# A change to a kernel

A Trainium2 kernel in raw Bass. Each change is traced through the code before it is run; then its result is given, and at the end why.

## The inputs

From the reference program:

~~~python
kernel_name = 'mk_recurrent_d2_jaxref_r8_56ee85'
~~~

The reference program's inputs, by name, type and shape:

~~~text
L0_attn_x: float32 [4, 1024, 128]
L0_attn_Wq: float32 [128, 128]
L0_attn_Wk: float32 [128, 128]
L0_attn_Wv: float32 [128, 128]
L0_attn_Wproj: float32 [128, 128]
L0_attn_lq1: float32 [8]
L0_attn_lk1: float32 [8]
L0_attn_lq2: float32 [8]
L0_attn_lk2: float32 [8]
L0_ffn_w_gate: float32 [352, 128]
L0_ffn_w_up: float32 [352, 128]
L0_ffn_w_down: float32 [128, 352]
L1_attn_Wq: float32 [128, 128]
L1_attn_Wk: float32 [128, 128]
L1_attn_Wv: float32 [128, 128]
L1_attn_Wo: float32 [128, 128]
L1_attn_norm_const: float32 [1, 16, 1, 1]
L1_ffn_wg: float32 [8, 128]
L1_ffn_w1: float32 [8, 256, 128]
L1_ffn_w3: float32 [8, 256, 128]
L1_ffn_w2: float32 [8, 128, 256]
~~~

## The kernel

This version passes the check below. Parts that the changes do not touch are left out, as marked.

~~~python
import math
from contextlib import ExitStack, contextmanager
import numpy as np
import concourse.bass as bass
from concourse import mybir
F32 = mybir.dt.float32
F16 = mybir.dt.float16
U32 = mybir.dt.uint32
ALU = mybir.AluOpType
ACT = mybir.ActivationFunctionType
AX = mybir.AxisListType
ds = bass.ds
P = 128
BATCH, T, C = 4, 1024, 128
# ... lines 15 to 20 left out
HD = 8
# ... lines 22 to 31 left out
EXPERTS, EI = 8, 256
# ... lines 33 to 38 left out
BODY = 6
TRIO = BODY // 2
BODIES = -(-((BATCH * 2 * T + EXPERTS * (P - 1)) // P) // BODY)
# ... lines 42 to 45 left out
LISTS = (0, HELD * BODY, BODIES * BODY)
# ... lines 47 to 64 left out
def once(eng, sem, count):
    if not (isinstance(count, int) and count <= 0):
        eng.wait_ge(sem, count)
# ... lines 68 to 75 left out
        def sem(name):
            sems.append(nc.alloc_semaphore(name=f"{label}_{name}"))
            return sems[-1]
# ... lines 79 to 85 left out
def project_phase(nc, io, m):
    with phase(nc, "project") as (sb, bank, sem), ExitStack() as ctx:
# ... lines 88 to 103 left out
        fp4_amax, fp4_scale, fp4_inverse = (sb(f"fp4_{n}", FP4 // BLK) for n in ("amax", "scale", "inverse"))
# ... lines 105 to 126 left out
        summed, rooted, rrms_made = (sem(n) for n in ("summed", "rooted", "rrms_made"))
# ... lines 128 to 134 left out
        part = [[x.rearrange("p (h s d) -> p h s d", s=4, d=HD) for x in pair] for pair in parts]
        rot_h = [x.rearrange("p (h d) -> p h d", d=HD) for x in rot]
        def rope(half, at):
            r = m.rope[:, half * GT * HD:(half + 1) * GT * HD].rearrange("p (t k) -> p t k", k=HD)
            return bcast(r[:, :, at:at + HD // 2], 2, 2 * HQK)
        def halves(x):
            return x.rearrange("p (t n d) -> p t n d", t=GT, d=HD // 2)
        def run(eng, body, after=lambda u: None):
# ... lines 143 to 160 left out
        def _(dve):
            def body(a, b, c, d):
                if c:
# ... lines 164 to 167 left out
                    nc.vector.tensor_tensor(halves(qcos), halves(qkn), rope(odd, 0), ALU.mult)
                    nc.vector.tensor_tensor(halves(qsin), halves(qkn), rope(odd, HD // 2), ALU.mult).then_inc(turned, 1)
                if a:
                    g, odd = a
                    once(dve, normed, g)
# ... lines 173 to 185 left out
                if c:
                    g, odd = c
                    dve.wait_ge(turned, g + 1)
                    once(dve, k_low, g)
# ... lines 190 to 196 left out
                if a:
# ... lines 198 to 201 left out
                    once(dve, xn_saved[odd], (g - odd) * 8)
                    once(dve, x_turned, g - 1)
# ... lines 204 to 207 left out
                if b:
                    g, odd = b
                    dve.wait_ge(squared, 2 * g + 2)
                    nc.vector.tensor_reduce(ssum, sq.rearrange("p (n d) -> p n d", d=HD), AX.X, ALU.add).then_inc(summed, 1)
                if b:
# ... lines 213 to 216 left out
                    for h in range(2):
                        dve.wait_ge(v_kept[h], g + 1)
                        tiles = slice(h * GT // 2, (h + 1) * GT // 2)
# ... lines 220 to 319 left out
        def _(act):
# ... lines 321 to 324 left out
            def body(a, b, c, d):
# ... lines 326 to 330 left out
                if b:
                    g, odd = b
                    for h in range(2):
                        act.wait_ge(qkv_made[h], g + 1)
                        tiles = slice(h * GT // 2, (h + 1) * GT // 2)
# ... lines 336 to 345 left out
                if b:
                    g, odd = b
                    act.wait_ge(summed, g + 1)
                    nc.scalar.activation(sroot, ssum, ACT.Sqrt, bias=m.eps_rms[:, 0:1], scale=1.0 / HD).then_inc(rooted, 1)
# ... lines 350 to 353 left out
                if d and not c:
# ... lines 355 to 359 left out
                    nc.scalar.activation(m.norm_div, norm_sig, ACT.Exp, scale=-math.log(T))
# ... lines 361 to 376 left out
            def after(u):
                if u == GROUPS - 2:
                    act.wait_ge(small_in, 16 * 5)
                    nc.scalar.activation(norm_exp, m.norm_in, ACT.Exp, scale=-1.0).then_inc(norm_raised, 1)
# ... lines 381 to 383 left out
        def _(pe):
# ... lines 385 to 387 left out
            def turn_quads(group, quads):
                g, odd = group
                for q in quads:
                    if q >= 2:
                        pe.wait_ge(qk_kept[q - 2], g + 1)
                    else:
                        once(pe, qk_kept[q + 2], g)
# ... lines 395 to 399 left out
            def body(a, b, c, d):
                if b:
# ... lines 402 to 405 left out
                    for h in range(2):
                        once(pe, half_normed[h], g)
                        once(pe, v_kept[h], g)
# ... lines 409 to 419 left out
                if a:
# ... lines 421 to 424 left out
                    once(pe, xt_kept, g)
# ... lines 426 to 443 left out
            def turn_weights(j):
                at = 0
                for src, rows, cols in jobs[j]:
                    ins = nc.tensor.transpose(ps_of[j][0:cols, at:at + rows], src, m.ident[0:rows, 0:rows])
                    at += rows
# ... lines 449 to 451 left out
def chunk_units():
    units = []
    for qc in range(NQC):
        def seg(j, at=0):
            off = max(0, j * P - qc * QC)
            return j, off, at, QC - off
# ... lines 458 to 462 left out
NU = len(UNITS)
LAST = [max(u for u, unit in enumerate(UNITS) if unit[0] == qc) for qc in range(NQC)]
FP4_PARTS = 7
def fp4_part(nc, dve, part, src, buf, out, floor, steps, count):
    amax, scale, inverse, power = buf
# ... lines 468 to 472 left out
    if part == 1:
        nc.vector.tensor_scalar(scale, amax, -1.0 / 6.0, -floor, ALU.mult, ALU.min).then_inc(steps[6], 1)
        dve.wait_ge(steps[6], count)
        return nc.vector.reciprocal(inverse, scale).then_inc(steps[1], 1)
# ... lines 477 to 488 left out
    return nc.vector.tensor_tensor(outb, outb, bcast(scale, 2, BLK), ALU.mult)
HEAD_SCALE = 1.0 / (2 * HD * (1.0 - LAMBDA_INIT) ** 2)
# ... lines 491 to 497 left out
def attention_phase(nc, io, m):
    with phase(nc, "attend") as (sb, bank, sem), ExitStack() as ctx:
# ... lines 500 to 513 left out
        x_buf = [sb(f"xq_{n}", GN // BLK) for n in ("amax", "scale", "inverse")] + [sb("xq_power", GN)]
        th, h, hq = sb("gate_tanh", INNER), sb("hidden", INNER), sb("hq", INNER)
        h_buf = [sb(f"hq_{n}", INNER // BLK) for n in ("amax", "scale", "inverse")] + [sb("hq_power", INNER)]
        hq_t = sb("hq_t", 3 * P)
        ty = sb("down_tanh", P)
        AO, NH = 2 * KB * RB, 2 * KB * RB // (2 * HD)
# ... lines 520 to 541 left out
        hq_made, h_turned, h_kept, down_made, ty_made, g_made = (
            sem(n) for n in ("hq_made", "h_turned", "h_kept", "down_made", "ty_made", "g_made"))
# ... lines 544 to 591 left out
        def _(pool):
# ... lines 593 to 600 left out
            def mask(it, k):
                slot, u = divmod(k, NU)
                for pair in range(2):
                    pool.wait_ge(exp_made[u][pair], 2 * it + slot + 1)
                    pool.sem_inc(mask_go, 1)
                    for _, _, at, _ in UNITS[u][1]:
                        edge = probs(k, pair)[:, :, at:at + P]
# ... lines 608 to 610 left out
            def square_heads(it):
                once(pool, head_var_made, it)
# ... lines 613 to 615 left out
            def quad(it, slot, last=False, heads_of=None):
                for u, (qc, segs) in enumerate(UNITS):
                    k = slot * NU + u
                    if u == 3 and not last:
                        once(pool, pv_made[NU - 1], 2 * it + slot)
# ... lines 621 to 647 left out
        def _(act):
            def exp(it, k, pair):
# ... lines 650 to 653 left out
                else:
                    once(act, pv_made[NU + u - PROBS // 2], 2 * it + slot)
                width = sum(seg[3] for seg in UNITS[u][1])
                scores = buffer("scores", k, pair).rearrange("p (s c) -> p s c", c=QC)
                nc.scalar.activation(probs(k, pair)[:, :, 0:width], scores[:, :, 0:width], ACT.Exp,
                                     scale=HD ** -0.5).then_inc(exp_made[u][pair], 1)
            def first_heads_dev(n):
                act.wait_ge(head_var_made, 2)
                once(act, first_rec_made, n)
                nc.scalar.activation(first_dev, m.head_var[:, 0:2 * NH], ACT.Sqrt, bias=m.eps_head[:, 0:1],
                                     scale=HEAD_SCALE).then_inc(first_dev_made, 1)
            def place(it, n):
                k, tick = divmod(n, 4)
                if (i := at_tile(n, GATE, 0)) is not None:
                    act.wait_ge(gate_made, 4 * it + i + 1)
                    nc.scalar.activation(th, buffer("gate", i)[:, 0:INNER], ACT.Tanh, scale=0.5).then_inc(th_made, 1)
                if k < STEPS and tick in (1, 3):
                    exp(it, k, tick // 2)
                if (i := at_tile(n, DOWN + 1, 0)) is not None:
                    act.wait_ge(down_made, 4 * it + i + 1)
                    nc.scalar.activation(ty, ps_f[:, 0:P], ACT.Tanh, scale=0.25).then_inc(ty_made, 1)
# ... lines 675 to 678 left out
        def _(dve):
# ... lines 680 to 695 left out
            def place(it, n):
                for slot in range(2):
                    for qc in range(NQC):
                        last = slot * NU + LAST[qc]
                        if n == 4 * (last + LAG) + 2:
                            dve.wait_ge(pv_made[LAST[qc]], 2 * it + slot + 1)
                            nc.vector.transpose(o_t[qc], ps_o).then_inc(o_kept[qc], 1)
                if n == 1:
                    dve.wait_ge(x_turned, it + 1)
                    once(dve, up_made, 4 * it)
# ... lines 706 to 725 left out
                if (i := at_tile(n, DOWN + 1, 2)) is not None:
                    dve.wait_ge(ty_made, 4 * it + i + 1)
                    nc.vector.scalar_tensor_tensor(out=m.g0[:, ds(it * GN + i * P, P)], in0=ty, scalar=1.0, in1=ps_f[:, 0:P],
# ... lines 729 to 753 left out
        def _(pe):
            def wait_free(it, *use):
# ... lines 756 to 762 left out
                elif user[0] == "gate":
                    once(pe, h_made, 4 * it + user[1] + 1)
                else:
                    once(pe, exp_made[user[1] % NU][user[2]], 2 * it + user[1] // NU + 1)
# ... lines 767 to 776 left out
            def scores(it, k, pair):
# ... lines 778 to 781 left out
                if u == 0:
                    once(pe, qk_staged[slot], 16 * it)
                wait_free(it, "scores", k, pair)
                dst = buffer("scores", k, pair)
                for j, off, at, cols in segs:
                    for s in range(2):
                        rows = slice(RB * (2 * pair + s), RB * (2 * pair + s + 1))
                        ins = nc.tensor.matmul(dst[:, s * QC + at:s * QC + at + cols], qk[rows, T + j * P:T + (j + 1) * P],
                                               qk[rows, qc * QC + off:(qc + 1) * QC], start=True, stop=True)
                ins.then_inc(s_made[u][pair], 1)
            def values(it, k):
# ... lines 793 to 796 left out
                if segs[0][0] == 0:
                    if qc >= 1:
                        pe.wait_ge(o_kept[qc - 1], 2 * it + slot + 1)
                    else:
                        once(pe, o_kept[NQC - 1], 2 * it + slot)
# ... lines 802 to 805 left out
                for j, off, at, cols in segs:
                    for s in range(QUADS):
                        ins = nc.tensor.matmul(ps_o[RB * s:RB * (s + 1), off:QC], v4[slot][:, j, s],
                                               probs(k, s // 2)[:, s % 2, at:at + cols],
                                               start=j == 0, stop=u in LAST and (j, off, at, cols) == segs[-1])
# ... lines 811 to 819 left out
            def turn_hidden(it, i):
                pe.wait_ge(hq_made, 4 * it + i + 1)
                once(pe, g_made, 4 * it + i)
# ... lines 823 to 872 left out
def linear_stage(nc, io, m, sb, bank, sem):
    HT = 2
    QKV = TB // HT
    NH = TB * HEADS0
# ... lines 877 to 893 left out
    before, earlier = sb("tokens_before", P), sb("parts_before", PARTS_OF * PARTS_OF)
# ... lines 895 to 897 left out
    tile_sel, tile_exp = sb("tile_select", 2 * PARTS_OF), sb("tile_expert", BODIES * BODY)
# ... lines 899 to 906 left out
    digit, word, carry = sb("digit", BODIES * BODY), sb("body_word", BODIES), sb("carried_word", BODIES)
    after = sb("next_expert", BODIES, U32)
# ... lines 909 to 943 left out
    def run(eng, turn):
        for u in range(BATCH):
            turn(u, heads=u + 2 < BATCH, tokens=u + 1 < BATCH, result=u >= 1)
    def bank_pair(part):
        return c4[:, (part % 2) * HT:(part % 2 + 1) * HT]
    def sync(sp):
# ... lines 950 to 953 left out
        for u in range(BATCH):
            for h in range(2):
                sp.wait_ge(normed[h], u + 1)
            once(sp, end_normed, u)
            once(sp, row_copied, 16 * u)
            sp.dma_start(rows[1][:, u * TB:(u + 1) * TB, 0:C],
                         rows[0][:, u * TB:(u + 1) * TB, 0:C]).then_inc(row_copied, 16)
    def vector(dve):
        def head_rstd(u):
            dve.wait_ge(hdev_made, 1)
            at = slice(u * NH, (u + 1) * NH)
            nc.vector.reciprocal(hrstd[:, at], hdev[:, at]).then_inc(hrstd_made, 1)
        def turn_heads(u):
            dve.wait_ge(head_normed, u)
            once(dve, proj_made, u)
# ... lines 969 to 975 left out
        def first_stat():
            for h in range(2):
                dve.wait_ge(proj_half if h == 0 else proj_made, 1)
                cols = slice(h * T // 2, (h + 1) * T // 2)
# ... lines 980 to 1003 left out
        def norm_terms(u):
            dve.wait_ge(sdev_made, u + 1)
            once(dve, normed[1], u)
# ... lines 1007 to 1033 left out
        def second_choice(u):
# ... lines 1035 to 1037 left out
            once(dve, rank_made, u)
# ... lines 1039 to 1042 left out
        def norm_qk(u, part):
# ... lines 1044 to 1046 left out
            if part == 0:
                once(dve, q_turned, u)
# ... lines 1049 to 1113 left out
        def place_tiles(g):
            at, width = slice(LISTS[g], LISTS[g + 1]), LISTS[g + 1] - LISTS[g]
# ... lines 1116 to 1121 left out
            nc.vector.scalar_tensor_tensor(out=tile_exp[:, at], in0=off, scalar=-16.0, in1=codes,
                                           op0=ALU.mult, op1=ALU.add)
            nc.vector.scalar_tensor_tensor(out=m.tile_place[:, at], in0=off, scalar=float(LISTS[g]),
# ... lines 1125 to 1130 left out
        def spell_words(g):
            lo, hi = LISTS[g] // BODY, LISTS[g + 1] // BODY
            at = slice(LISTS[g], LISTS[g + 1])
            word_step(nc.vector.scalar_tensor_tensor(out=tile_exp[:, at], in0=tile_exp[:, at], scalar=EXPERTS - 1.0, in1=digit[:, at],
# ... lines 1135 to 1138 left out
        def spell_bodies(g):
            lo, hi = LISTS[g] // BODY, LISTS[g + 1] // BODY
            one, last = max(lo, 1), max(lo - 1, 0)
# ... lines 1142 to 1145 left out
            word_step(nc.vector.tensor_copy(after[:, last:hi - 1], by_body[:, last + 1:hi, 0]), g, 5)
            word_step(nc.vector.tensor_scalar(after[:, last:hi - 1], after[:, last:hi - 1], 3 * (BODY + 2), None,
                                              ALU.logical_shift_left), g, 6)
            nc.vector.tensor_tensor(m.body_experts[:, last:hi - 1], m.body_experts[:, last:hi - 1], after[:, last:hi - 1],
# ... lines 1150 to 1197 left out
        def turn(u, heads=True, tokens=True, result=True):
# ... lines 1199 to 1205 left out
            if tokens:
                gate(u + 1)
            norm_sums(u, 1)
            if not tokens:
# ... lines 1210 to 1215 left out
            if tokens:
                stat(u + 1)
            if not tokens:
                place_tiles(0)
            norm_qk(u, 2)
            if tokens:
                norm_terms(u + 1)
            norm_sums(u, 3)
            if not tokens:
# ... lines 1225 to 1228 left out
            if tokens:
# ... lines 1230 to 1237 left out
    def gpsimd(pool):
# ... lines 1239 to 1264 left out
        def turn(u, heads=True, tokens=True, result=True):
# ... lines 1266 to 1274 left out
    def scalar(act):
# ... lines 1276 to 1279 left out
        def norm(u):
            act.wait_ge(shift_made, u + 1)
            for h in range(2 if u else 1):
                for j in half(h)[:TB if h == 0 else TB // 2 - SHARE]:
                    ins = nc.scalar.activation(token(u * TB + j), m.x[:, u * T + j * P:u * T + (j + 1) * P], ACT.Identity,
                                               bias=shift[:, j:j + 1], scale=rstd[:, j:j + 1])
                ins.then_inc(normed[h], 1)
        def keep_x(u, h):
            cols = slice(h * T // 2, (h + 1) * T // 2)
            act.wait_ge(x_turned[h], u + 1)
            nc.scalar.activation(xt[:, cols], ps_f[:, cols], ACT.Copy).then_inc(xt_kept[h], 1)
        def square_qk(u, part):
# ... lines 1292 to 1294 left out
            else:
                once(act, nsum_made[QKV - 1], u)
# ... lines 1297 to 1309 left out
        def keep_s(u):
            act.wait_ge(s_made, u + 1)
            nc.scalar.activation(batch(m.s1, u), ps_b, ACT.Copy).then_inc(s_kept, 1)
        nc.scalar.activation(hdev, m.head_var, ACT.Sqrt, bias=m.eps_head[:, 0:1],
                             scale=HEAD_SCALE).then_inc(hdev_made, 1)
        dev(0), norm(0), keep_x(0, 0), keep_x(0, 1), square_qk(0, 0), root_qk(0, 0)
        def turn(u, heads=True, tokens=True, result=True):
# ... lines 1317 to 1322 left out
            if tokens:
                dev(u + 1)
            square_qk(u, 3)
            if tokens:
                norm(u + 1)
            root_qk(u, 3)
            if tokens:
# ... lines 1330 to 1335 left out
        def last(what):
# ... lines 1337 to 1343 left out
        nc.scalar.activation(warm, m.eps_ln, ACT.Silu)
        return last
    def tensor(pe):
# ... lines 1347 to 1349 left out
        def project(u):
            once(pe, y_turned, u)
            once(pe, route, routed(u - 1, 0))
# ... lines 1353 to 1358 left out
        def turn_x(u):
            for h in range(2):
# ... lines 1361 to 1364 left out
                if h == 1:
                    once(pe, end_normed, u)
# ... lines 1367 to 1378 left out
        def project_qkv(u, part):
            if part >= 2:
                pe.wait_ge(qk_normed[part - 2], u + 1)
            else:
                once(pe, qk_normed[QKV + part - 2], u)
# ... lines 1384 to 1388 left out
        def count_ranks(u):
# ... lines 1390 to 1393 left out
            once(pe, s_kept, u)
            rank = ps_b[:, 512:512 + LG + EXPERTS]
            nc.tensor.matmul(rank, before16, hot, start=True, stop=False)
            for j in range(1, TB + 1):
                ins = nc.tensor.matmul(rank[:, j * EXPERTS:LG + EXPERTS], ones16, hot[:, 0:LG + EXPERTS - j * EXPERTS],
                                       start=False, stop=j == TB)
            ins.then_inc(rank_made, 1)
        def multiply_kv(u, part):
            if part == QKV - 2 and u + 1 < BATCH:
                pe.wait_ge(gated, u + 2)
                stay_awake(6)
            pe.wait_ge(qk_normed[part], u + 1)
            pe.wait_ge(v_kept[part], u + 1)
            if part == 0:
                once(pe, s_kept, u)
            for j in range(part * HT, (part + 1) * HT):
                ins = nc.tensor.matmul(ps_b[:, 0:P], v[:, j * P:(j + 1) * P], qk_tile[:, j, C:2 * C],
                                       start=j == 0, stop=j == TB - 1)
            if part == QKV - 1:
                ins.then_inc(kv_made, 1)
        def turn_q(u):
            pe.wait_ge(kvo_kept, u + 1)
            pe.wait_ge(route, routed(u, 13))
            for j in range(TB):
                ins = nc.tensor.transpose(ps_b[:, j * P:(j + 1) * P], qk_tile[:, j, 0:C], m.ident)
            ins.then_inc(q_turned, 1)
        def multiply_kvo(u):
            pe.wait_ge(kv_masked, u + 1)
            nc.tensor.matmul(ps_b[:, P:2 * P], kv, m.att_w[:, 7 * P:8 * P], start=True, stop=True).then_inc(kvo_made, 1)
        def attend(u):
            pe.wait_ge(qt_kept, u + 1)
            for j in range(TB):
                ins = nc.tensor.matmul(ps_b[:, j * P:(j + 1) * P], q_t[:, j * P:(j + 1) * P], kvo, start=True, stop=True)
            ins.then_inc(s_made, 1)
        project(0)
        for _ in range(24):
            nc.tensor.matmul(ps_b[:, 512:512 + P], m.ident, m.ident, start=True, stop=True)
        turn_x(0)
        route_logits(0), project_qkv(0, 0)
        def turn(u, heads=True, tokens=True, result=True):
            if tokens:
                project(u + 1)
            project_qkv(u, 1)
            if result:
                attend(u - 1)
            project_qkv(u, 2)
            count_ranks(u)
            project_qkv(u, 3)
            for part in range(QKV - 1):
                multiply_kv(u, part)
            if tokens:
                turn_x(u + 1)
                route_logits(u + 1)
            multiply_kv(u, QKV - 1)
            if tokens:
                project_qkv(u + 1, 0)
                stay_awake(2)
                multiply_kvo(u)
                stay_awake(3)
                turn_q(u)
        def last(what):
            if what == "multiplied":
                multiply_kvo(FIRST)
            if what == "turned":
                turn_q(FIRST)
            if what == "attended":
                attend(FIRST)
        run(pe, turn)
        return last
    stage = Memory()
    stage.sync, stage.vector, stage.gpsimd, stage.scalar, stage.tensor = sync, vector, gpsimd, scalar, tensor
    stage.lists_made, stage.words_made, stage.scattered, stage.w_loaded, stage.s_kept = (
        lists_made, words_made, scattered, w_loaded, s_kept)
    stage.wide = [*y, prod]
    stage.long = [qk, xt, v]
    stage.banks = [ps_c[:, i * 512:(i + 1) * 512] for i in range(4)] + [ps_f[:, 512:], ps_f[:, 0:512], ps_b[:, 0:512], ps_b[:, 512:]]
    return stage
def expert_stage(nc, io, out, m, L, sb, bank, sem):
    SB, APART = BODY, 2
    TT = 4
# ... lines 1474 to 1480 stand in the diff
    _, silu, act_e, y_out = (cut(x, 0, (3, EI)) if n == 3 else cut(x, 0, (2, TRIO * P)) for x, n in zip(L.wide, (3, 3, 3, 2)))
    w_now = cut(m.y_t, 0, (2, 2 * EI)) + cut(m.att_w, 0, (1, 2 * EI))
    x_t = cut(L.wide[2], 3 * EI, (2, P)) + cut(L.wide[3], 2 * TRIO * P, (1, P))
    goal, spare = sb("goal", BODIES * BODY, U32), sb("spare_row", BODY, U32)
    goal_now = [sb(f"goal_now{i}", TRIO, U32) for i in range(2)]
    y_in = cut(m.ao, 0, (LINE, 2 * TT * P))
    y_sum = cut(L.long[0], 0, (LINE, TT * P))
    ty = cut(L.long[1], 0, (LINE // 2, TT * P)) + cut(L.long[2], 0, (LINE // 2, TT * P))
    res = cut(m.g0, 0, (HANDS, TT * P))
    ps_h, ps_x = L.banks[0:3], L.banks[3:5]
    ps_y = L.banks[5:7]
    spare_made = sem("spare_made")
    share_made, weight_made = ([sem(f"{n}{i}") for i in range(2)] for n in ("share_made", "weight_made"))
    x_loaded = [sem(f"x_loaded{i}") for i in range(2)]
    x_turned = [sem(f"x_turned{i}") for i in range(SB)]
    xt_kept, w_kept, h_made, silu_made, a_made, y_made, y_kept = (
        sem(n) for n in (
            "xt_kept", "w_kept", "h_made", "silu_made", "a_made", "y_made", "y_kept"))
    goal_kept, goal_set, y_sent = ([sem(f"{n}{i}") for i in range(2)] for n in ("goal_kept", "goal_set", "y_sent"))
    res_made = [sem(f"res_made{k}") for k in range(HANDS)]
    y_loaded, summed, ty_made, scaled, stored = (
# ... lines 1502 to 1507 stand in the diff
    x_tile = lambda s: x_in[s // TRIO][:, s % TRIO * ROW:s % TRIO * ROW + C]
    choice = lambda k, w: y_in[k % LINE].rearrange("p (t w c) -> p t w c", w=2, c=C)[:, :, w]
    tile = lambda x, k, j: x[k % LINE][:, j * P:(j + 1) * P]
    tokens = lambda x, k: x[:, k * TT * P:(k + 1) * TT * P]
    def nth(b, s):
        return SB * b + s + 1
    def experts(eng, b):
        word = eng.value_load(m.body_experts[0:1, ds(b, 1)], min_val=0, max_val=EXPERTS ** (SB + 3) - 1)
        known = {}
        def expert(i):
            if i not in known:
                known[i] = (word >> (3 * i)) & (EXPERTS - 1)
            return known[i]
        return expert
    def run(eng, pairs, rest, apart=1, listed=HELD - 1, known=lambda: None):
        pairs(0, first=True)
        for b in range(1, apart):
            pairs(b)
        if apart < listed:
            with eng.Fori(apart, listed) as b:
                pairs(b)
        known()
        with eng.Fori(listed, BODIES - AMID) as b:
            pairs(b)
        for n in range(AMID):
            b = BODIES - AMID + n
            pairs(b, end=b == BODIES - 1, part=n)
        rest(BODIES - 1)
# ... lines 1536 to 1542 stand in the diff
                places = [sp.value_load(m.tile_place[0:1, ds(BODY * (b + 1) + s, 1)], min_val=0, max_val=PLACES - 1)
                          for s in range(TRIO * i, TRIO * i + TRIO)]
                sp.wait_ge(x_turned[TRIO * i + TRIO - 1], b + 1)
                sp.wait_ge(goal_kept[i], b + 1)
                sp.wait_ge(share_made[i], b + 1)
                for j in range(TRIO):
                    copy_tile(sp, m, TRIO * i + j, places[j]).then_inc(x_loaded[i], 16)
        def load_y(k):
            once(sp, summed[k % LINE], k // LINE)
            sp.dma_start(by_tile(y_in[k % LINE]), y_v[:, 2 * k * TT:2 * (k + 1) * TT]).then_inc(y_loaded[k % LINE], 16)
        def store(k):
            sp.wait_ge(res_made[k], 1)
            sp.dma_start(out_v[:, k * TT:(k + 1) * TT], by_tile(res[k])).then_inc(stored[k % LINE], 16)
        OLD = SEEN // BODY
        def rows_of(u):
            sp.wait_ge(L.scattered[u], 16 * 2 * TB)
        for u in range(EARLIER):
            rows_of(u)
        sp.wait_ge(L.lists_made, 1)
        for s in range(BODY):
            load_tile(sp, m, s, s).then_inc(x_loaded[s // TRIO], 16)
        load_next(0)
        with sp.Fori(1, HELD - 1) as b:
            load_next(b)
        sp.wait_ge(L.lists_made, 2)
        rows_of(EARLIER)
        with sp.Fori(HELD - 1, WHOLE // 2 - 1) as b:
            load_next(b)
        load_next(WHOLE // 2 - 1, of=(0,))
        rows_of(FIRST)
        load_next(WHOLE // 2 - 1, of=(1,))
        with sp.Fori(WHOLE // 2, OLD + 1) as b:
            load_next(b)
        load_next(OLD + 1, of=(0,))
        for i in range(2):
            sp.wait_ge(y_sent[i], 16 * TRIO * ((-(-SEEN // TRIO) + 1 - i) // 2))
        load_y(0), load_y(1)
        load_next(OLD + 1, of=(1,))
        load_y(2), load_y(3)
        load_y(4), load_y(5)
# ... lines 1583 to 1596 stand in the diff
        def send(b, i):
            pool.wait_ge(goal_set[i], b + 1)
            for j in range(TRIO):
                pool.wait_ge(y_kept, nth(b, TRIO * i + j))
# ... lines 1601 to 1609 stand in the diff
            for i in range(2):
                n = 2 * b + i
                scatter_rows(pool, m, later[n * len(later) // (2 * EARLY):(n + 1) * len(later) // (2 * EARLY)], L.scattered[FIRST])
                send(b, i)
# ... lines 1614 to 1624 stand in the diff
            dve.wait_ge(silu_made, nth(b, s))
            nc.vector.tensor_tensor(act_e[c], silu[c], ps_h[c][:, EI:2 * EI], ALU.mult).then_inc(a_made, 1)
        def keep_goal(b, i):
            dve.wait_ge(x_loaded[i], 16 * TRIO * (b + 1))
            nc.vector.tensor_tensor(goal[:, ds(BODY * b + TRIO * i, TRIO)],
                                    x_in[i].bitcast(U32).rearrange("p (j c) -> p j c", c=ROW)[:, :, C],
                                    spare[:, TRIO * i:TRIO * (i + 1)], ALU.max).then_inc(goal_kept[i], 1)
        def weigh(b, i):
            dve.wait_ge(share_made[i], b + 1)
            nc.vector.tensor_scalar(weight[i], share[i], 1.0, None, ALU.add).then_inc(weight_made[i], 1)
        def keep_y(b, s):
            dve.wait_ge(y_made, nth(b, s))
            if s % TRIO == 0:
                i = s // TRIO
                once(dve, y_sent[i], 16 * TRIO * b)
                dve.wait_ge(goal_kept[i], b + 1)
                nc.vector.tensor_tensor(goal_now[i], goal[:, ds(BODY * b + TRIO * i, TRIO)], spare[:, TRIO * i:TRIO * (i + 1)],
                                        ALU.max).then_inc(goal_set[i], 1)
            dve.wait_ge(weight_made[s // TRIO], b + 1)
            nc.vector.tensor_scalar(y_out[s // TRIO][:, s % TRIO * P:(s % TRIO + 1) * P], ps_y[s % 2][:, 0:P],
                                    weight[s // TRIO][:, s % TRIO:s % TRIO + 1], None, ALU.mult).then_inc(y_kept, 1)
        def sum_choices(k):
            dve.wait_ge(y_loaded[k % LINE], 16 * (k // LINE + 1))
            nc.vector.tensor_tensor(by_tile(y_sum[k % LINE]), choice(k, 0), choice(k, 1), ALU.add).then_inc(summed[k % LINE], 1)
# ... lines 1649 to 1657 stand in the diff
                    keep_goal(b, s // TRIO)
                activate(b, s)
                if isinstance(b, int) and b < APART:
                    list_rest(b, s)
                if s % TRIO == 1:
                    weigh(b, s // TRIO)
                if s >= 2:
                    keep_y(b, s - 2)
                elif not first:
                    keep_y(b - 1, SB + s - 2)
                if (k := hand_at(part, s, 4)) is not None:
                    sum_choices(k)
                if (k := hand_at(part, s, 6)) is not None and k < 2 * AMID - 1:
                    finish(k)
        def rest(b):
# ... lines 1673 to 1681 stand in the diff
        def keep_x(b, s):
            act.wait_ge(x_turned[s], b + 1)
            nc.scalar.activation(x_t[s % 3], ps_x[s % 2][:, 0:P], ACT.Copy).then_inc(xt_kept, 1)
        def keep_w(b, s, expert):
            once(act, h_made, nth(b, s - 3))
            nc.scalar.activation(w_now[s % 3], m.w13[:, ds(expert * (2 * EI), 2 * EI)], ACT.Copy).then_inc(w_kept, 1)
        def share_out(b, i):
            act.wait_ge(x_loaded[i], 16 * TRIO * (b + 1))
            once(act, weight_made[i], b)
            nc.scalar.activation(share[i], x_in[i].rearrange("p (j c) -> p j c", c=ROW)[:, :, C + 1], ACT.Tanh,
                                 scale=0.5).then_inc(share_made[i], 1)
        def gate(k):
            act.wait_ge(summed[k % LINE], k // LINE + 1)
            nc.scalar.activation(ty[k % LINE], y_sum[k % LINE], ACT.Silu, scale=0.5).then_inc(ty_made[k % LINE], 1)
        def pairs(b, first=False, end=False, part=None):
            expert = experts(act, b)
            for s in range(SB):
                if s % TRIO == 0:
                    share_out(b, s // TRIO)
                act.wait_ge(h_made, nth(b, s))
                nc.scalar.activation(silu[s % 3], ps_h[s % 3][:, 0:EI], ACT.Silu).then_inc(silu_made, 1)
                if s + 2 < SB:
                    keep_x(b, s + 2)
                elif not end:
                    keep_x(b + 1, s + 2 - SB)
                if s + 3 < SB:
                    keep_w(b, s + 3, expert(s + 5))
                elif not end:
                    if s + 3 == SB:
                        ahead = experts(act, b + 1)
                    keep_w(b + 1, s + 3 - SB, ahead(s + 5 - SB))
                if first and s == 0:
                    last("turned")
                if first and s == 1:
                    last("kept")
# ... lines 1717 to 1724 stand in the diff
        act.wait_ge(L.words_made, WORD_STEPS)
        first = experts(act, 0)
        keep_w(0, 0, first(2))
        last("multiplied")
        for s in range(1, 3):
            keep_w(0, s, first(s + 2))
        run(act, pairs, rest, listed=HELD - 2, known=lambda: act.wait_ge(L.words_made, 2 * WORD_STEPS))
    def tensor(pe, last):
        def turn_x(b, s):
            if s % TRIO == 0:
                pe.wait_ge(x_loaded[s // TRIO], 16 * TRIO * (b + 1))
            once(pe, xt_kept, nth(b, s - 2))
            nc.tensor.transpose(ps_x[s % 2][:, 0:P], x_tile(s), m.ident).then_inc(x_turned[s], 1)
        def up(b, s):
            pe.wait_ge(xt_kept, nth(b, s))
            pe.wait_ge(w_kept, nth(b, s))
            once(pe, a_made, nth(b, s - 3))
            for f in range(4):
                ins = nc.tensor.matmul(ps_h[s % 3][:, f * P:(f + 1) * P], w_now[s % 3][:, f * P:(f + 1) * P], x_t[s % 3],
                                       start=True, stop=True)
            ins.then_inc(h_made, 1)
        def down(b, s, expert):
            pe.wait_ge(a_made, nth(b, s))
            once(pe, y_kept, nth(b, s - 2))
            for c in range(2):
                ins = nc.tensor.matmul(ps_y[s % 2][:, 0:P], act_e[s % 3][:, c * P:(c + 1) * P],
                                       m.w2[:, ds(expert * EI + c * P, P)], start=c == 0, stop=c == 1)
            ins.then_inc(y_made, 1)
        def pairs(b, first=False, end=False, part=None):
            expert = experts(pe, b)
            for s in range(SB):
                if s >= 1:
                    up(b, s)
                if s + 2 < SB:
                    turn_x(b, s + 2)
                elif not end:
                    turn_x(b + 1, s + 2 - SB)
                if first and s == 0:
                    last("turned")
                if first and s == 1:
                    last("attended")
                if first and s == 3:
                    pe.wait_ge(L.s_kept, BATCH)
                if s >= 2:
                    down(b, s - 2, expert(s))
                elif not first:
                    down(b - 1, SB + s - 2, expert(s))
            if not end:
                up(b + 1, 0)
        def rest(b):
            expert = experts(pe, b)
            for s in (SB - 2, SB - 1):
                down(b, s, expert(s + 2))
        for s in range(2):
            turn_x(0, s)
        last("multiplied")
        up(0, 0)
        pe.wait_ge(L.w_loaded, 32)
        pe.wait_ge(L.words_made, WORD_STEPS)
        run(pe, pairs, rest, known=lambda: pe.wait_ge(L.words_made, 2 * WORD_STEPS))
    stage = Memory()
    stage.sync, stage.vector, stage.gpsimd, stage.scalar, stage.tensor = sync, vector, gpsimd, scalar, tensor
    stage.prepare = prepare
    return stage
def routed_phase(nc, io, out, m):
    with phase(nc, "routed") as (sb, bank, sem), ExitStack() as ctx:
        def named(make, stage):
            return lambda name, *rest: make(f"{stage}_{name}", *rest)
        L = linear_stage(nc, io, m, *(named(f, "linear") for f in (sb, bank, sem)))
        E = expert_stage(nc, io, out, m, L, *(named(f, "expert") for f in (sb, bank, sem)))
        block = ctx.enter_context(nc.Block())
        @block.sync
        def _(sp):
            L.sync(sp)
            E.sync(sp)
        @block.vector
        def _(dve):
            list_rest = L.vector(dve)
            E.vector(dve, list_rest)
        @block.gpsimd
# ... lines 1805 to 1809 left out
        def _(act):
            last = L.scalar(act)
            E.scalar(act, last)
        @block.tensor
        def _(pe):
            last = L.tensor(pe)
            E.tensor(pe, last)
def build(nc, io, out):
    with ExitStack() as ctx:
# ... lines 1819 to 1841 left out
        m.s1 = sb("attn1_out", BATCH * T)
        m.rows = [sb(f"rows{c}", TILES * ROW) for c in range(2)]
        m.slot_index = [[sb(f"slot_index{u}_{c}", TB, U32) for c in range(2)] for u in range(BATCH)]
        m.tile_place = sb("tile_place", BODIES * BODY, U32)
        m.x_pairs = [sb(f"x_pairs{i}", TRIO * ROW) for i in range(2)]
        m.body_experts = sb("body_experts", BODIES, U32)
# ... lines 1848 to 1883 left out
~~~

## The check

Each version is built for the chip and then run in the instruction-level simulator with its race detector on. The run must end, and the outputs must be finite and agree with the reference within bounds. A version can fail by a data race, a semaphore race, a deadlock, NaN or inf, wrong values, a read of memory that it has not written, or a refusal by the build. The simulator fills memory that was never written with NaN and refuses most reads of bytes that still belong to an earlier tile. The race detector takes semaphore waits and drains, with what follows from them, as order. Queue order serves between TensorE's matmuls and transposes, except in the row-tile case below; on another engine it does not order a compute instruction's write after an earlier compute instruction's read, whatever the distance. It also counts as data races, when nothing orders them, two engines on one PSUM bank and 32-partition quadrant, reads included; two matmuls from different row tiles of one tiling mode into one bank and quadrant; and two Pool instructions in which different Q7 cores both read or both write the same 16 partitions, the cores being counted from each operand's start partition. A wait on an engine's compute instruction covers its earlier compute instructions. Most reads of SBUF or PSUM bytes last written under another tensor's name are refused, padding included.

## Change 1, to the kernel above

~~~diff
--- before.py
+++ after.py
@@ -1474,7 +1474,7 @@
     HANDS, LINE = TILES // TT, 4
     AMID = 2
     EARLY = WHOLE * TRIO // BODY - 1
-    ADDED = 3
+    HALVED = HANDS - 2
     share, weight = ([sb(f"{n}{i}", TRIO) for i in range(2)] for n in ("share", "weight"))
     x_in = m.x_pairs
     cut = lambda x, at, n: [x[:, at + i * n[1]:at + (i + 1) * n[1]] for i in range(n[0])]
@@ -1502,6 +1502,7 @@
         [sem(f"{n}{k}") for k in range(LINE)] for n in (
             "y_loaded", "summed", "ty_made", "scaled", "stored"))
     send_go = sem("send_go")
+    half_loaded = [sem(f"half_loaded{n}") for n in range(4)]
     y_v = m.outputs[SPARE:SPARE + 2 * BATCH * T].rearrange("(n p) c -> p n c", p=P)
     out_v = out.rearrange("b (t p) c -> p (b t) c", p=P)
     by_tile = lambda x: x.rearrange("p (t c) -> p t c", c=C)
@@ -1536,7 +1537,7 @@
     def hand_at(part, s, late):
         k, rest = divmod(BODY * part + s - late, 2) if part is not None else (-1, 0)
         return k if rest == 0 and 0 <= k < 2 * AMID else None
-    ends = range(2 * AMID, HANDS)
+    halves = lambda h: slice(h * TT // 2, (h + 1) * TT // 2)
     def sync(sp):
         def load_next(b, of=(0, 1)):
             for i in of:
@@ -1583,14 +1584,26 @@
         store(0), store(1)
         for i in range(2):
             sp.wait_ge(y_sent[i], 16 * TRIO * BODIES)
-        load_y(6), load_y(7)
-        for k in range(2, HANDS):
+        for k in range(HALVED, HANDS):
+            once(sp, summed[k % LINE], k // LINE)
+            for h in range(2):
+                at = 2 * k * TT + h * TT
+                sp.dma_start(by_tile(y_in[k % LINE])[:, h * TT:(h + 1) * TT], y_v[:, at:at + TT]).then_inc(half_loaded[2 * (k - HALVED) + h], 16)
+        for k in range(2, HALVED):
             store(k)
+        for k in range(HALVED, HANDS):
+            for h in range(2):
+                at = k * TT + h * TT // 2
+                sp.wait_ge(res_made[k], h + 1)
+                sp.dma_start(out_v[:, at:at + TT // 2], by_tile(res[k])[:, halves(h)]).then_inc(stored[k % LINE], 16)
         for i in range(2):
             sp.wait_ge(x_loaded[i], 16 * TRIO * BODIES)
         for k in range(LINE):
-            sp.wait_ge(y_loaded[k], 16 * HANDS // LINE)
-            sp.wait_ge(stored[k], 16 * HANDS // LINE)
+            late = k + LINE >= HALVED
+            sp.wait_ge(y_loaded[k], 16 * (HANDS // LINE - late))
+            sp.wait_ge(stored[k], 16 * (HANDS // LINE + late))
+        for loaded in half_loaded:
+            sp.wait_ge(loaded, 16)
     def prepare(pool):
         nc.gpsimd.iota(spare, pattern=[[P, BODY]], base=0, channel_multiplier=1).then_inc(spare_made, 1)
     def gpsimd(pool):
@@ -1601,9 +1614,6 @@
                 pool.sem_inc(send_go, 1)
                 pool.indirect_dma_start(m.outputs, bass.IndirectOffsetOnAxis(goal_now[i][:, j:j + 1], 0),
                                         y_out[i][:, j * P:(j + 1) * P], None).then_inc(y_sent[i], 16)
-        def add_x(k):
-            pool.wait_ge(scaled[k % LINE], k // LINE + 1)
-            nc.gpsimd.tensor_tensor(res[k], res[k], tokens(m.x, k), ALU.add).then_inc(res_made[k], 1)
         scatter_rows(pool, m, [(FIRST * TB + j, c) for j in range(SOON) for c in range(2)], L.scattered[FIRST])
         later = [(t, c) for t in range(FIRST * TB + SOON, TILES) for c in range(2)]
         for b in range(EARLY):
@@ -1614,11 +1624,8 @@
         with pool.Fori(EARLY, BODIES - 1) as b:
             for i in range(2):
                 send(b, i)
-        add_x(0)
-        send(BODIES - 1, 0)
-        add_x(1)
-        send(BODIES - 1, 1)
-        add_x(2)
+        for i in range(2):
+            send(BODIES - 1, i)
     def vector(dve, list_rest):
         def activate(b, s):
             c = s % 3
@@ -1649,9 +1656,18 @@
         def finish(k):
             dve.wait_ge(ty_made[k % LINE], k // LINE + 1)
             nc.vector.tensor_tensor(res[k], ty[k % LINE], tokens(m.s1, k), ALU.mult).then_inc(scaled[k % LINE], 1)
-            if k >= ADDED:
-                dve.wait_ge(scaled[k % LINE], k // LINE + 1)
-                nc.vector.tensor_tensor(res[k], res[k], tokens(m.x, k), ALU.add).then_inc(res_made[k], 1)
+            dve.wait_ge(scaled[k % LINE], k // LINE + 1)
+            nc.vector.tensor_tensor(res[k], res[k], tokens(m.x, k), ALU.add).then_inc(res_made[k], 1)
+        def sum_half(k, h):
+            dve.wait_ge(half_loaded[2 * (k - HALVED) + h], 16)
+            nc.vector.tensor_tensor(by_tile(y_sum[k % LINE])[:, halves(h)], choice(k, 0)[:, halves(h)], choice(k, 1)[:, halves(h)],
+                                    ALU.add).then_inc(summed[k % LINE], 1)
+        def finish_half(k, h):
+            at = slice(h * TT * P // 2, (h + 1) * TT * P // 2)
+            dve.wait_ge(ty_made[k % LINE], k // LINE + 1 + h)
+            nc.vector.tensor_tensor(res[k][:, at], ty[k % LINE][:, at], tokens(m.s1, k)[:, at], ALU.mult).then_inc(scaled[k % LINE], 1)
+            dve.wait_ge(scaled[k % LINE], k // LINE + 1 + h)
+            nc.vector.tensor_tensor(res[k][:, at], res[k][:, at], tokens(m.x, k)[:, at], ALU.add).then_inc(res_made[k], 1)
         def pairs(b, first=False, end=False, part=None):
             for s in range(SB):
                 if s % TRIO == 0:
@@ -1673,9 +1689,16 @@
             for s in (SB - 2, SB - 1):
                 keep_y(b, s)
             finish(2 * AMID - 1)
-            for k in ends[::2]:
+            for k in range(2 * AMID, HALVED, 2):
                 sum_choices(k), sum_choices(k + 1)
                 finish(k), finish(k + 1)
+            for k in range(HALVED, HANDS):
+                for h in range(2):
+                    sum_half(k, h)
+                    if (k, h) != (HALVED, 0):
+                        last, part = (k, 0) if h else (k - 1, 1)
+                        finish_half(last, part)
+            finish_half(HANDS - 1, 1)
         dve.wait_ge(spare_made, 1)
         run(dve, pairs, rest, apart=APART)
     def scalar(act, last):
@@ -1717,8 +1740,13 @@
                 if (k := hand_at(part, s, 5)) is not None:
                     gate(k)
         def rest(b):
-            for k in ends[::2]:
+            for k in range(2 * AMID, HALVED, 2):
                 gate(k), gate(k + 1)
+            for k in range(HALVED, HANDS):
+                for h in range(2):
+                    at = slice(h * TT * P // 2, (h + 1) * TT * P // 2)
+                    act.wait_ge(summed[k % LINE], k // LINE + 1 + h)
+                    nc.scalar.activation(ty[k % LINE][:, at], y_sum[k % LINE][:, at], ACT.Silu, scale=0.5).then_inc(ty_made[k % LINE], 1)
         for s in range(2):
             keep_x(0, s)
         act.wait_ge(L.w_loaded, 32)
~~~

### Trace

1. The hunks in order.
- Constants: `ADDED = 3` goes, `HALVED = HANDS - 2` comes.
- Four semaphores `half_loaded0..3` are added.
- `ends` is replaced by `halves(h)`, a slice of `TT // 2` tiles.
- SP: hands `HALVED..HANDS-1` load in two DMAs each into `y_in[k % LINE]` and store in two DMAs each from `res[k]`; the closing counts on `y_loaded`, `stored` and `half_loaded` change.
- Pool: `add_x` and its three calls go.
- DVE: `finish` always does the add on `res[k]`; `sum_half` and `finish_half` are new, and `rest` is reordered over `y_sum`, `ty`, `res`.
- ACT: `rest` runs the last hands as half-width Silu from `y_sum` to `ty`.

2. Constants. `TT = 4`, `LINE = 4`, `AMID = 2`. The line for `TILES` is left out. The removed `load_y(6), load_y(7)` were the last loads and each slot counted `16 * HANDS // LINE`, so HANDS = 8 (32 tiles of 128 tokens from 4 x 1024). Thus HALVED = 6, and the halved hands are 6 and 7, in slots 2 and 3.

3. Names. Does any use of `ADDED`, `ends` or `add_x` survive? `ADDED` stood in `finish`, `ends` in the two `rest` bodies, `add_x` in the Pool body; all are rewritten, and the other lines of `expert_stage` are printed without them. In DVE `rest`, `last, part = ...` makes locals; nothing else in that function uses those names. Closed.

4. Shapes of the load. `y_in[2]` has 2·4·128 = 1024 columns, eight blocks under `by_tile`. Half h takes blocks 4h..4h+3 from `y_v` blocks `2*k*TT + h*TT`: for k=6, 48..51 and 52..55; for k=7, 56..59 and 60..63. The union equals the old `2*k*TT:2*(k+1)*TT`. `choice` reads block 2t+w; `halves(0)` is t = 0,1, hence blocks 0..3, and `halves(1)` is t = 2,3, hence blocks 4..7. Each sum reads only what its own `half_loaded[2 * (k - HALVED) + h]` covers, indices 0..3. One DMA per semaphore with a wait for 16 is the full completion that the Trainium skill's DMA page asks for.

5. Is `y_in[2]` overwritten while `sum_choices(2)` still reads it? SP has `once(sp, summed[k % LINE], k // LINE)`, which is `summed[2] >= 1` for 6 and `summed[3] >= 1` for 7. Those are the increments of `sum_choices(2)` and `(3)`, issued by DVE at part 1, s = 2 and 4. Could another increment meet value 1? The next on `summed[2]` is `sum_half(6,0)`, which follows on the same queue and needs the load itself. The DRAM rows are ordered by the retained waits `y_sent[i], 16 * TRIO * BODIES` just above. Closed for both halves, as the wait precedes both DMAs.

6. DVE `rest`, by hand: `finish(3)`; k=4: sum 4, sum 5, finish 4, finish 5. Then (6,0): sum_half(6,0) only. (6,1): sum_half(6,1), finish_half(6,0). (7,0): sum_half(7,0), finish_half(6,1). (7,1): sum_half(7,1), finish_half(7,0). Last: finish_half(7,1). Every half is summed and finished exactly once, with its sum first.

7. Semaphore values, slot 2. `summed[2]`: 1 from hand 2, then 2 and 3. ACT waits `k // LINE + 1 + h` = 2, 3. `ty_made[2]`: 1 from `gate(2)`, then 2, 3; DVE waits 2, 3. `scaled[2]`: 1 from `finish(2)`, then 2, 3, waited by DVE as 2, 3. Slot 3 is alike, with `finish(3)` giving 1 before the halves. Each has one incrementing engine, in order, so no value has two possible authors.

8. `res_made[6]` and `[7]` reach 1 then 2; SP waits `h + 1`. For k = 0..5 each reaches 1 through the now unconditional add in `finish`. Store half 0 reads columns 0..255 of `res[6]` while DVE may write 256..511: `at = slice(h * TT * P // 2, ...)` gives 0..255 and 256..511, disjoint, and `by_tile(res[k])[:, halves(h)]` covers the same columns. `out_v` blocks `k * TT + h * 2` give 24,25 / 26,27 / 28,29 / 30,31: complete and disjoint.

9. Reuse of `y_sum[2]`: its earlier reader is `gate(2)` on ACT. DVE waited `ty_made[2] >= 1` in `finish(2)` before `sum_half(6,0)`, which closes the read and, through it, the older write. Slot 3 closes through `finish(3)` at the start of `rest`.

10. Reuse of `ty[2]`: ACT's half write could run over the multiply of `finish(2)` on DVE. ACT waits `summed[2] >= 2`, the increment of `sum_half(6,0)`, which lies after `finish(2)` on DVE; a wait on an engine's compute instruction covers its earlier compute instructions. For slot 3, `sum_half(7,0)` follows `finish(3)`. While ACT reads the first half of `y_sum`, DVE writes only the second.

11. Same-engine read after write in `finish_half`: the multiply writes `res[k][:, at]`, the add reads it. The Trainium skill's Vector page warns that the drain does not make this safe without a semaphore; here `dve.wait_ge(scaled[k % LINE], k // LINE + 1 + h)` stands between. `finish` keeps the same wait for k = 0..2, newly on DVE. The add's output coincides exactly with its first input. `m.x` is only read by the printed expert and linear code, and DVE already read it for k >= 3.

12. Does removing Pool's adds lose an order? They waited on `scaled` and incremented `res_made`; both are now on DVE. `send` has its own waits on `goal_set` and `y_kept`, so it did not depend on `add_x`. No Pool access to `res` or `m.x` remains in the printed expert code.

13. Deadlock. SP waits at `store(0)` for `finish(0)`, at DVE part 1 s=0, needing `gate(0)` on ACT at part 0 s=5, after `sum_choices(0)` at part 0 s=4. None needs a later SP line: `load_y(0..5)` are already issued, with 4 and 5 needing only `summed[0]` and `summed[1]`. Then `y_sent` needs the last `keep_y`, which precede `finish(3)`. `finish(3)` needs `gate(3)` at ACT part 1 s=5, from `sum_choices(3)`. The half loads come before `store(2)`, so `sum_half` is never behind that store or a later one. ACT `rest` runs 4, 5, then (6,0)...(7,1), the order of the DVE sums; `finish_half(6,0)` needs only `sum_half(6,0)`.

14. Closing counts. `late = k + LINE >= HALVED` is false for k=0,1 and true for 2,3. `y_loaded`: 32, 32, 16, 16; issued 2, 2, 1, 1 DMAs. `stored`: 32, 32, 48, 48; slot 2 gets `store(2)` and two halves, 48. Several stores in flight share `stored[2]`, but the only wait is for the total. `half_loaded` each gets 16 and is waited on.

15. Operands. All new DVE operands are SBUF from partition 0 with matching `[128, 2, 128]` or `[128, 256]` shapes; ACT's are SBUF fp32. No SBUF is added. Four semaphores are added; the total cannot be formed because many names are left out.

16. Weighing. No fault follows from the printed lines. The riskiest new access is ACT's half write into `ty[2]` over what `finish(2)` read, closed by `act.wait_ge(summed[k % LINE], k // LINE + 1 + h)`. What remains is the unseen semaphore total. The forecast is a pass.

Verdict before the run: it passes the check (chance of passing: 94 in 100).

### Result

The version passed the check. It also gave the right result on a Trainium2 chip.

## Why change 1 passed

A near version failed with a semaphore race:

~~~text
SemaphoreRace: DVE (I-5372) waits for semaphore $217 routed_expert_y_loaded2 >= 32, which can be met by SP (I-4406) (incremented it to 32) and also by SP (I-4407) (incremented it to 48): on hardware the wait may pass after either.
~~~

From that version to this one:

~~~diff
--- before.py
+++ after.py
@@ -1503,4 +1503,5 @@
             "y_loaded", "summed", "ty_made", "scaled", "stored"))
     send_go = sem("send_go")
+    half_loaded = [sem(f"half_loaded{n}") for n in range(4)]
     y_v = m.outputs[SPARE:SPARE + 2 * BATCH * T].rearrange("(n p) c -> p n c", p=P)
     out_v = out.rearrange("b (t p) c -> p (b t) c", p=P)
@@ -1588,5 +1589,5 @@
             for h in range(2):
                 at = 2 * k * TT + h * TT
-                sp.dma_start(by_tile(y_in[k % LINE])[:, h * TT:(h + 1) * TT], y_v[:, at:at + TT]).then_inc(y_loaded[k % LINE], 16)
+                sp.dma_start(by_tile(y_in[k % LINE])[:, h * TT:(h + 1) * TT], y_v[:, at:at + TT]).then_inc(half_loaded[2 * (k - HALVED) + h], 16)
         for k in range(2, HALVED):
             store(k)
@@ -1599,7 +1600,9 @@
             sp.wait_ge(x_loaded[i], 16 * TRIO * BODIES)
         for k in range(LINE):
-            ways = HANDS // LINE + (k + LINE >= HALVED)
-            sp.wait_ge(y_loaded[k], 16 * ways)
-            sp.wait_ge(stored[k], 16 * ways)
+            late = k + LINE >= HALVED
+            sp.wait_ge(y_loaded[k], 16 * (HANDS // LINE - late))
+            sp.wait_ge(stored[k], 16 * (HANDS // LINE + late))
+        for loaded in half_loaded:
+            sp.wait_ge(loaded, 16)
     def prepare(pool):
         nc.gpsimd.iota(spare, pattern=[[P, BODY]], base=0, channel_multiplier=1).then_inc(spare_made, 1)
@@ -1657,5 +1660,5 @@
             nc.vector.tensor_tensor(res[k], res[k], tokens(m.x, k), ALU.add).then_inc(res_made[k], 1)
         def sum_half(k, h):
-            dve.wait_ge(y_loaded[k % LINE], 16 * (k // LINE + 1 + h))
+            dve.wait_ge(half_loaded[2 * (k - HALVED) + h], 16)
             nc.vector.tensor_tensor(by_tile(y_sum[k % LINE])[:, halves(h)], choice(k, 0)[:, halves(h)], choice(k, 1)[:, halves(h)],
                                     ALU.add).then_inc(summed[k % LINE], 1)
~~~

The easiest place to break is the pair of half loads into `y_in[k % LINE]`. SP issues both with no wait between them, and DVE must know that a given half has landed before `sum_half` reads it.

The near version counted both on `y_loaded[k % LINE]`. For hand 6 (slot 2) its first wait was `16 * (k // LINE + 1 + h)` = 32, after hand 2's load had given 16. The two half loads then raised the count to 32 and 48. The message reports exactly that: `routed_expert_y_loaded2 >= 32` can be met by either SP increment. I-4406 and I-4407 are likely those two DMAs. The message gives the checker's rule. The Trainium skill's DMA page gives the reason: a DMA's 16 engines finish independently, so with two DMAs in flight on one semaphore the later one's early completions can fill the count while part of the earlier half is stale.

Here each half load has its own semaphore, `.then_inc(half_loaded[2 * (k - HALVED) + h], 16)`, and `sum_half` waits for 16 on that index. Only one DMA can meet each wait. The reload of the buffer stays ordered by `once(sp, summed[k % LINE], k // LINE)`, ahead of both halves.

The trace in hindsight. The forecast was right. Step 4 decided it: it pairs each `choice` half with the blocks of its own load and notes one DMA per `half_loaded` semaphore with a wait for 16. Step 16 ranked a different access as riskiest, but step 4 had already closed the one that broke the near version. Step 14 rightly accepted shared counting on `stored[2]`, because the printed wait there is for the total of 48.

Step 2 inferred HANDS = 8 because the `TILES` line is left out; the near message's 32 and 48 on `y_loaded2` fit it. Step 15 could not form the semaphore total; the build's success settles that the four more fit.

To carry over. When one DMA load is split into two that are in flight together and a consumer waits for each half separately, check that each half has its own completion semaphore; a shared one is sound only for a wait on the total.
